# A change to a kernel

A Trainium2 kernel in Tile for eight cores. Each change is traced through the code before it is run; then its result is given, and at the end why.

## The inputs

From the reference program:

~~~python
kernel_name = 'mk_decoder_postln_d1_seqx_r4_33bc7c'
~~~

The reference program's inputs, by name, type and shape, before any split over the cores:

~~~text
x: bfloat16 [16, 256, 256]
ctx_2048: bfloat16 [16, 77, 512]
L0_attn_Wqkv: bfloat16 [256, 768]
L0_attn_Wproj: bfloat16 [256, 256]
L0_attn_bproj: bfloat16 [256]
L0_xattn_w_qkv: bfloat16 [768, 256]
L0_xattn_w_proj: bfloat16 [256, 256]
L0_xattn_b_proj: bfloat16 [256]
L0_ffn_router_w: bfloat16 [8, 256]
L0_ffn_router_b: bfloat16 [8]
L0_ffn_gate_w: bfloat16 [8, 1024, 256]
L0_ffn_up_w: bfloat16 [8, 1024, 256]
L0_ffn_down_w: bfloat16 [8, 256, 1024]
~~~

## The kernel

This version passes the check below.

~~~python
import contextlib
import concourse.bass as bass
import concourse.tile as tile
from concourse import mybir
from concourse.libnrt import PhysicalAddress, get_dma_mask_from_physical, logical_to_physical_core_id
FP32 = mybir.dt.float32
BF16 = mybir.dt.bfloat16
U32 = mybir.dt.uint32
AF = mybir.ActivationFunctionType
ALU = mybir.AluOpType
AX = mybir.AxisListType
B = 2
N = 256
C = 256
H = 16
D = 16
NC = 77
T = 4
E = 8
F = 1024
CAP = 96
MAIN = 64
REM = 32
EPS = 1e-5
NEG = -1e30
GROUPS = [list(range(8))]
def input_shard_spec():
    all8 = ("core_a", "core_b", "hbm")
    return {
        "x": (all8, None, None),
        "ctx_2048": (all8, None, None),
        "L0_ffn_gate_w": (all8, None, None),
        "L0_ffn_up_w": (all8, None, None),
        "L0_ffn_down_w": (all8, None, None),
    }
def first_bits(mask, n):
    out = 0
    for _ in range(n):
        low = mask & -mask
        assert low, "too few engines"
        out |= low
        mask ^= low
    return out
def bc(ap, pos, n):
    v = ap.unsqueeze(pos)
    shape = list(v.shape)
    shape[pos] = n
    return v.to_broadcast(shape)
def kernel(tc, ins, outs):
    nc = tc.nc
    ins = {k: v[tuple(slice(None) for _ in v.shape)] for k, v in ins.items()}
    x, ctx = ins["x"], ins["ctx_2048"]
    out = outs[0][:, :, :]
    wqkv, wproj, bproj = ins["L0_attn_Wqkv"], ins["L0_attn_Wproj"], ins["L0_attn_bproj"]
    wqkv2, wproj2, bproj2 = ins["L0_xattn_w_qkv"], ins["L0_xattn_w_proj"], ins["L0_xattn_b_proj"]
    rw, rb = ins["L0_ffn_router_w"], ins["L0_ffn_router_b"]
    gw, uw, dw = ins["L0_ffn_gate_w"], ins["L0_ffn_up_w"], ins["L0_ffn_down_w"]
    with contextlib.ExitStack() as ctxs, tc.sbuf_pool(name="sb", bufs=1) as sb, tc.psum_pool(name="ps", bufs=1) as ps, \
         tc.manual_schedule(engines={mybir.EngineType.PE, mybir.EngineType.Activation}):
        def tl(name, shape, dt=BF16, tag=None, bufs=1):
            return sb.tile(shape, dt, name=name, tag=tag or name, bufs=bufs)
        def bank(tag, shape, dt=FP32):
            return ps.tile(shape, dt, name=tag, tag=tag, bufs={"sc": 2, "av": 2, "m": 2}[tag])
        queue = []
        now = [0]
        def later(n, fn):
            queue.append((now[0] + n, len(queue), fn))
        def tick():
            now[0] += 1
            while True:
                due = [q for q in queue if q[0] <= now[0]]
                if not due:
                    return
                q = min(due, key=lambda q: q[:2])
                queue.remove(q)
                q[2]()
        def flush():
            while queue:
                tick()
        x_sb = [tl(f"x_sb{b}", [128, 2, C]) for b in range(B)]
        w_qkv = tl("w_qkv", [128, 2, 768])
        nc.sync.dma_start(x_sb[0][:], x[0].rearrange("(u p) c -> p u c", p=128))
        nc.scalar.dma_start(w_qkv[:], wqkv.rearrange("(k p) c -> p k c", p=128))
        nc.sync.dma_start(x_sb[1][:], x[1].rearrange("(u p) c -> p u c", p=128))
        raw = tl("raw", [128, 6144])
        gw_n = raw[:, 0:2048].rearrange("p (k c) -> p k c", c=C)
        uw_n = raw[:, 2048:4096].rearrange("p (k c) -> p k c", c=C)
        dw_n = raw[:, 4096:6144].rearrange("p (k c) -> p k c", c=F)
        nc.sync.dma_start(gw_n, gw.rearrange("e (k p) c -> p (e k) c", p=128))
        nc.scalar.dma_start(uw_n, uw.rearrange("e (k p) c -> p (e k) c", p=128))
        nc.sync.dma_start(dw_n, dw.rearrange("e (k p) c -> p (e k) c", p=128))
        w_proj = tl("w_proj", [128, 2, C])
        nc.scalar.dma_start(w_proj[:], wproj.rearrange("(k p) c -> p k c", p=128))
        bp_bc = tl("bp_bc", [128, C])
        nc.sync.dma_start(bp_bc[:], bproj.partition_broadcast(128))
        w2_n = tl("w2_n", [128, 6, C])
        nc.sync.dma_start(w2_n[:], wqkv2.rearrange("(k p) c -> p k c", p=128))
        ctx_sb = tl("ctx_sb", [NC, B, 512])
        nc.sync.dma_start(ctx_sb[:], ctx.rearrange("b m c -> m b c"))
        wp2_n = tl("wp2_n", [128, 2, C])
        nc.sync.dma_start(wp2_n[:], wproj2.rearrange("(k p) c -> p k c", p=128))
        bp2_bc = tl("bp2_bc", [128, C])
        nc.sync.dma_start(bp2_bc[:], bproj2.partition_broadcast(128))
        rw_n = tl("rw_n", [E, C])
        nc.sync.dma_start(rw_n[:], rw)
        rb_n = tl("rb_n", [1, E])
        nc.sync.dma_start(rb_n[:], rb.unsqueeze(0))
        ones = tl("ones", [128, 128])
        nc.vector.memset(ones[:], 1.0)
        warm = bank("av", [128, 512])
        for _ in range(20):
            nc.tensor.matmul(warm[:, 0:128], ones[:], ones[:], start=True, stop=True)
        ident = tl("ident", [128, 128])
        nc.gpsimd.affine_select(out=ident[:], in_=ones[:], pattern=[[-1, 128]], compare_op=ALU.is_equal,
                                fill=0.0, base=0, channel_multiplier=1)
        hmask = tl("hmask", [128, 8, 64])
        nc.gpsimd.memset(hmask[:], 1.0)
        nc.gpsimd.affine_select(out=hmask[:], in_=hmask[:], pattern=[[-16, 8], [0, 64]], compare_op=ALU.is_ge,
                                fill=0.0, base=0, channel_multiplier=1)
        nc.gpsimd.affine_select(out=hmask[:], in_=hmask[:], pattern=[[16, 8], [0, 64]], compare_op=ALU.is_ge,
                                fill=0.0, base=15, channel_multiplier=-1)
        identf = tl("identf", [128, 128], FP32)
        nc.gpsimd.tensor_copy(identf[:], ident[:])
        neghalf = tl("neghalf", [128, 1], FP32)
        nc.gpsimd.memset(neghalf[:], -0.5)
        KS = [0, 56, 120, 176]
        band = tl("band", [80, 4, 64])
        nc.gpsimd.memset(band[:], 0.0)
        for j in range(4):
            off = KS[j] - 64 * j
            nc.gpsimd.affine_select(out=band[:, j, :], in_=band[:, j, :], pattern=[[1, 64]], compare_op=ALU.is_ge,
                                    fill=NEG, base=8 - off, channel_multiplier=-1)
            nc.gpsimd.affine_select(out=band[:, j, :], in_=band[:, j, :], pattern=[[-1, 64]], compare_op=ALU.is_ge,
                                    fill=NEG, base=8 + off, channel_multiplier=1)
        v1 = [tl(f"v1{b}", [80, 4, H, 17]) for b in range(B)]
        v2 = [tl(f"v2{b}", [128, 2, H, 17]) for b in range(B)]
        ve = tl("ve", [NC, B, H, 17])
        for t_ in (v1[0], v1[1], v2[0], v2[1], ve):
            nc.gpsimd.memset(t_[:].rearrange("p a h e -> p (a h) e")[:, :, 16:17], 1.0)
        upper = tl("upper", [128, 128])
        nc.gpsimd.affine_select(out=upper[:], in_=ones[:], pattern=[[1, 128]], compare_op=ALU.is_gt,
                                fill=0.0, base=0, channel_multiplier=-1)
        iota_e = tl("iota_e", [128, E], FP32)
        nc.gpsimd.iota(iota_e[:], pattern=[[1, E]], base=0, channel_multiplier=0, allow_small_or_imprecise_dtypes=True)
        iota_s = tl("iota_s", [128, CAP])
        nc.gpsimd.iota(iota_s[:], pattern=[[1, CAP]], base=1, channel_multiplier=0, allow_small_or_imprecise_dtypes=True)
        x1b = [tl(f"x1b{b}", [128, 2, C], FP32) for b in range(B)]
        x1h = [tl(f"x1h{b}", [128, 2, C]) for b in range(B)]
        x2h = [tl(f"x2h{b}", [128, 2, C], tag=f"x1h{b}") for b in range(B)]
        x2l = [tl(f"x2l{b}", [128, 2, C]) for b in range(B)]
        w_gu = tl("w_gu", [128, E, 4096])
        early = tl("early", [128, E * 2048], tag="w_dn")
        w_mine = tl("w_mine", [128, 6144])
        w2T = tl("w2T", [128, 2, 768])
        wp2T = tl("wp2T", [128, 2, C])
        rwT = tl("rwT", [128, 2, E], FP32)
        keT = tl("keT", [128, 2, B, NC])
        def ln_stats(src):
            st = tl("st", [128, 6], FP32, bufs=4)
            nc.vector.bn_stats(st[:], src)
            mv = tl("mv", [128, 2], FP32, bufs=4)
            nc.vector.bn_aggr(mv[:], st[:])
            rs = tl("rs", [128, 1], FP32, bufs=4)
            nc.vector.tensor_scalar_add(rs[:], mv[:, 1:2], EPS)
            nc.gpsimd.tensor_tensor(rs[:], rs[:], neghalf[:], op=ALU.pow)
            return mv[:, 0:1], rs[:]
        def normalise(eng, dst, src, mr):
            eng.tensor_scalar(dst, src, mr[0], mr[1], op0=ALU.subtract, op1=ALU.mult)
        def broadcast(dst, src):
            with tc.collective(replica_groups=GROUPS, shared_outs=[dst], sems=1) as cc:
                (recv,) = cc.sems
                inc = cc.remote_dma_broadcast_einops(dst, src, remote_sem=recv, repeat="R p f -> S p R f")
                cc.wait_inc(recv, inc, acquire=[dst])
        def to_rank0(cc, sem, dst, src):
            for arm in tc.SwitchCoreId([mybir.EngineType.Pool]):
                rank = arm.logical % 8
                root = logical_to_physical_core_id(arm.logical - rank, arm.node_id_4)
                pa = PhysicalAddress.from_phys(root, node_id=arm.node_id_4)
                mask = first_bits(get_dma_mask_from_physical(int(arm) % 128, root), 8)
                cc.remote_dma(dst[:, rank], src, remote_sem=sem, pid=pa.pnc, routing_id=pa.rid, dma_engine_mask=mask)
                if rank == 0:
                    cc.wait_inc(sem, 64, acquire=[dst])
        weight_tiles = {}
        def weights():
            for wi, wn in enumerate((gw_n, uw_n)):
                for k in range(2):
                    pt = bank("m", [128, 1024], BF16)
                    for f in range(8):
                        nc.tensor.transpose(pt[:, f * 128:(f + 1) * 128], wn[:, f, k * 128:(k + 1) * 128], ident[:])
                    dst = w_mine[:, wi * 2048 + k * 1024: wi * 2048 + (k + 1) * 1024]
                    (nc.scalar.copy if k else nc.vector.tensor_copy)(dst, pt[:])
                    yield
            broadcast(w_gu[:], w_mine[:, 0:4096])
            for g in range(2):
                pt = bank("m", [128, 1024], BF16)
                for f4 in range(4):
                    f = g * 4 + f4
                    for k in range(2):
                        nc.tensor.transpose(pt[:, f4 * 256 + k * 128: f4 * 256 + (k + 1) * 128],
                                            dw_n[:, k, f * 128:(f + 1) * 128], ident[:])
                dst = w_mine[:, 4096 + g * 1024: 4096 + (g + 1) * 1024]
                (nc.scalar.copy if g else nc.vector.tensor_copy)(dst, pt[:])
                yield
            w_dn = weight_tiles["dn"] = tl("w_dn", [128, E, 2048])
            broadcast(w_dn[:], w_mine[:, 4096:6144])
            yield
        def setup2():
            for b in range(B):
                nc.gpsimd.tensor_copy(ve[:, b, :, 0:16], ctx_sb[:, b, 256:512].rearrange("m (h d) -> m h d", d=16))
            for k in range(2):
                pt = bank("m", [128, 1024], BF16)
                for m in range(6):
                    nc.tensor.transpose(pt[:, m * 128:(m + 1) * 128], w2_n[:, m, k * 128:(k + 1) * 128], ident[:])
                (nc.scalar.copy if k else nc.vector.tensor_copy)(w2T[:, k, :], pt[:, 0:768])
                yield
            pt = bank("m", [128, 1024], BF16)
            for k in range(2):
                for m in range(2):
                    nc.tensor.transpose(pt[:, k * 256 + m * 128:k * 256 + (m + 1) * 128], wp2_n[:, m, k * 128:(k + 1) * 128], ident[:])
                nc.tensor.transpose(pt[:, 512 + k * 8:512 + k * 8 + 8], rw_n[:, k * 128:(k + 1) * 128], ident[0:E, 0:E])
            nc.vector.tensor_copy(wp2T[:].rearrange("p k c -> p (k c)"), pt[:, 0:512])
            nc.vector.tensor_copy(rwT[:].rearrange("p k c -> p (k c)"), pt[:, 512:528])
            yield
            pt = bank("m", [128, 1024], BF16)
            for a in range(2):
                for b in range(B):
                    o = (a * 2 + b) * 128
                    nc.tensor.transpose(pt[:, o:o + NC], ctx_sb[:, b, a * 128:(a + 1) * 128], ident[0:NC, 0:NC])
            ptv = pt[:, 0:512].rearrange("p (a b m) -> p a b m", a=2, b=2)[:, :, :, 0:NC]
            nc.vector.tensor_copy(keT[:], ptv)
            yield
        def to_T(src):
            xT = tl("xT", [128, 2, 256], bufs=2)
            pt = bank("m", [128, 2, 2, 128], BF16)
            for k in range(2):
                for u in range(2):
                    nc.tensor.transpose(pt[:, k, u, :], src[:, u, k * 128:(k + 1) * 128], ident[:])
            nc.vector.tensor_copy(xT[:], pt[:].rearrange("p k u t -> p k (u t)"))
            return xT
        def project_q(xT, w):
            q = tl("q", [128, 2, 256], bufs=2)
            pq = bank("m", [128, 2, 256])
            for a in range(2):
                for k in range(2):
                    nc.tensor.matmul(pq[:, a, :], w[:, k, a * 128:(a + 1) * 128], xT[:, k, :], start=k == 0, stop=k == 1)
            nc.scalar.copy(q[:], pq[:])
            return q
        def per_head(q, b, late=None):
            qm_t = tl("qm", [128, 4096]) if b == 0 else late if late is not None else tl("qm1", [128, 6144], tag="raw")
            qm = qm_t[:, 0:4096].rearrange("p (a h q) -> p a h q", a=2, h=8)
            for a in range(2):
                nc.vector.tensor_mul(qm[:, a].rearrange("p h (r q) -> p h r q", r=4),
                                     bc(q[:, a, :].rearrange("p (r q) -> p r q", r=4), 1, 8), bc(hmask[:], 2, 4))
            return qm
        def project_k(xT, w):
            kT = tl("kT", [128, 2, 256], bufs=2)
            pq = bank("m", [128, 2, 256])
            for a in range(2):
                for k in range(2):
                    nc.tensor.matmul(pq[:, a, :], w[:, k, 256 + a * 128:256 + (a + 1) * 128], xT[:, k, :], start=k == 0, stop=k == 1)
            nc.scalar.copy(kT[:], pq[:])
            return kT
        def attn_tail(av, w, resid, done):
            avv = av[:, 0:H * 17].rearrange("p (h e) -> p h e", e=17)
            rc = tl("rc", [128, H], FP32, bufs=4)
            nc.vector.reciprocal(rc[:], avv[:, :, 16])
            ao = tl("ao", [128, H, 16], bufs=2)
            nc.vector.tensor_mul(ao[:], avv[:, :, 0:16], bc(rc[:], 2, 16))
            def step2():
                pt = bank("m", [128, 2, 128], BF16)
                for k in range(2):
                    nc.tensor.transpose(pt[:, k, :], ao[:].rearrange("p h d -> p (h d)")[:, k * 128:(k + 1) * 128], ident[:])
                aoT = tl("aoT", [128, 2, 128], bufs=2)
                (nc.vector.tensor_copy if w is wp2T else nc.scalar.copy)(aoT[:], pt[:])
                def step3():
                    pp = bank("m", [128, C])
                    for k in range(2):
                        nc.tensor.matmul(pp[:], aoT[:, k, :], w[:, k, :], start=k == 0, stop=k == 1)
                    y = tl("y", [128, C], FP32, bufs=2)
                    nc.vector.tensor_add(y[:], pp[:], resid)
                    done(y, ln_stats(y[:]))
                later(1, step3)
            later(1, step2)
        def p1_proj(b, st):
            for u in range(2):
                nc.gpsimd.tensor_add(x1b[b][:, u, :], x_sb[b][:, u, :], bp_bc[:])
            xT = to_T(x_sb[b])
            yield
            q = project_q(xT, w_qkv)
            if b:
                st["q_all"] = q
            else:
                st["q"] = per_head(q, b)
            yield
            st["k"] = project_k(xT, w_qkv)
            yield
            for jp in range(2):
                pv = bank("m", [128, 2, 256])
                for j2 in range(2):
                    c0 = KS[jp * 2 + j2]
                    for k in range(2):
                        nc.tensor.matmul(pv[0:80, j2, :], xT[:, k, c0:c0 + 80], w_qkv[:, k, 512:768], start=k == 0, stop=k == 1)
                (nc.vector.tensor_copy if jp else nc.scalar.copy)(
                    v1[b][:, 2 * jp:2 * jp + 2, :, 0:16], pv[0:80].rearrange("p j (h d) -> p j h d", d=16))
                yield
        def p1_attn(b, st):
            qT, kT = st["q"], st["k"]
            for jp in range(2):
                cell = {}
                for blk in range(2):
                    sc = bank("sc", [128, 2, 8, 64])
                    for j2 in range(2):
                        j = jp * 2 + j2
                        nc.tensor.matmul(sc[0:80, j2], kT[:, blk, KS[j]:KS[j] + 80], qT[:, blk, :, 64 * j:64 * j + 64],
                                         start=True, stop=False)
                        nc.tensor.matmul(sc[0:80, j2], ident[0:80, 0:80], bc(band[:, j, :], 1, 8), start=False, stop=True)
                    pT = tl("pT", [128, 1024], bufs=3)
                    pv = pT[0:80].rearrange("p (j h q) -> p j h q", j=2, h=8)
                    nc.scalar.activation(pv, sc[0:80], AF.Exp, scale=0.25)
                    def do_av(blk=blk, pv=pv, jp=jp, cell=cell):
                        if blk == 0:
                            cell["av"] = bank("av", [128, 512])
                        av = cell["av"]
                        for h8 in range(8):
                            h = blk * 8 + h8
                            for j2 in range(2):
                                nc.tensor.matmul(av[64 * j2:64 * j2 + 64, h * 17:(h + 1) * 17], pv[:, j2, h8, :],
                                                 v1[b][:, jp * 2 + j2, h, :], start=True, stop=True, tile_position=(0, 64 * j2))
                        if blk == 1:
                            def done(y, mr, u=jp):
                                normalise(nc.vector, x1h[b][:, u, :], y[:], mr)
                                normalise(nc.vector, x1b[b][:, u, :], y[:], mr)
                                nc.gpsimd.tensor_add(x1b[b][:, u, :], x1b[b][:, u, :], bp2_bc[:])
                            attn_tail(av, w_proj, x1b[b][:, jp, :], done)
                    later(2, do_av)
                    tick()
                    yield
        def p2_proj(b, st):
            x1T = to_T(x1h[b])
            yield
            st["q"] = per_head(project_q(x1T, w2T), b)
            yield
            st["k"] = project_k(x1T, w2T)
            yield
            pv = bank("m", [128, 2, 256])
            for u in range(2):
                for k in range(2):
                    nc.tensor.matmul(pv[:, u, :], x1T[:, k, u * 128:(u + 1) * 128], w2T[:, k, 512:768], start=k == 0, stop=k == 1)
            nc.vector.tensor_copy(v2[b][:, :, :, 0:16], pv[:].rearrange("p u (h d) -> p u h d", d=16))
            yield
        def p2_attn(b, st):
            qT, kT = st["q"], st["k"]
            cell = {}
            first = [True, True]
            for kb in range(3):
                kp = NC if kb == 0 else 128
                for blk in range(2):
                    for hh in range(2):
                        sc = bank("sc", [128, 4, 256])
                        lhs = keT[:, blk, b, :] if kb == 0 else kT[:, blk, (kb - 1) * 128:kb * 128]
                        for h2 in range(2):
                            h0 = hh * 4 + h2 * 2
                            nc.tensor.matmul(sc[0:kp, 2 * h2:2 * h2 + 2, :], lhs, qT[:, blk, h0:h0 + 2, :], start=True, stop=True)
                        pT = tl("pT", [128, 1024], bufs=3)
                        nc.scalar.activation(pT[0:kp], sc[0:kp].rearrange("p h q -> p (h q)"), AF.Exp, scale=0.25)
                        def do_av(kb=kb, kp=kp, blk=blk, hh=hh, pT=pT):
                            if not cell:
                                cell["av"] = [bank("av", [128, 512]) for _ in range(2)]
                            for h4 in range(4):
                                h = blk * 8 + hh * 4 + h4
                                vv = ve[:, b, h, :] if kb == 0 else v2[b][:, kb - 1, h, :]
                                for u in range(2):
                                    o = h4 * 256 + u * 128
                                    nc.tensor.matmul(cell["av"][u][:, h * 17:(h + 1) * 17], pT[0:kp, o:o + 128], vv,
                                                     start=first[u], stop=kb == 2, skip_group_check=True)
                                    first[u] = False
                            if kb == 2 and blk == 1 and hh == 1:
                                for u in range(2):
                                    def done(y, mr, u=u):
                                        x2f = tl("x2f", [128, C], FP32, bufs=2)
                                        st["x2f", u] = x2f
                                        normalise(nc.vector, x2f[:], y[:], mr)
                                        nc.gpsimd.tensor_copy(x2h[b][:, u, :], x2f[:])
                                        nc.gpsimd.tensor_sub(x2l[b][:, u, :], x2f[:], x2h[b][:, u, :])
                                    attn_tail(cell["av"][u], wp2T, x1b[b][:, u, :], done)
                        later(2, do_av)
                        tick()
                        yield
        def route(b, st):
            pt = bank("m", [128, 2, 2, 128])
            for u in range(2):
                for k in range(2):
                    nc.tensor.transpose(pt[:, u, k, :], s2[b]["x2f", u][:, k * 128:(k + 1) * 128], identf[:])
            x2T = tl("x2T", [128, 2, 2, 128], FP32)
            (nc.scalar.copy if b else nc.vector.tensor_copy)(x2T[:], pt[:])
            yield
            lgp = bank("m", [128, 2, E])
            for u in range(2):
                nc.tensor.matmul(lgp[:, u, :], ones[0:1, :], rb_n[:], start=True, stop=False)
                for k in range(2):
                    nc.tensor.matmul(lgp[:, u, :], x2T[:, u, k, :], rwT[:, k, :], start=False, stop=k == 1)
            m8 = tl("m8", [128, 2, 8], FP32)
            i8 = tl("i8", [128, 2, 8], U32)
            for u in range(2):
                nc.vector.max(m8[:, u, :], lgp[:, u, :])
                nc.vector.max_index(i8[:, u, :], m8[:, u, :], lgp[:, u, :])
            oh = tl("oh", [128, 2, 2, E], FP32)
            nc.vector.tensor_tensor(oh[:], bc(bc(iota_e[:], 1, 2), 1, 2), bc(i8[:, :, 0:2], 3, E), op=ALU.is_equal)
            oh1, oh2 = oh[:, :, 0, :], oh[:, :, 1, :]
            A = tl("A", [128, 2, E])
            nc.vector.tensor_add(A[:], oh1, oh2)
            yield
            pos = bank("m", [128, 2, E])
            nc.tensor.matmul(pos[:], upper[:], A[:], start=True, stop=False, skip_group_check=True)
            nc.tensor.matmul(pos[:, 1, :], ones[:], A[:, 0, :], start=False, stop=True, skip_group_check=True)
            posm = tl("posm", [128, 2, E])
            nc.vector.scalar_tensor_tensor(posm[:], pos[:], 1.0, A[:], op0=ALU.add, op1=ALU.mult)
            P_t = tl("P_t", [128, 2, 768], tag="w_qkv")
            Pm = P_t[:, :, 0:512].rearrange("p u (e s) -> p u e s", e=E)
            Pr = P_t[:, :, 512:768].rearrange("p u (e s) -> p u e s", e=E)
            for u in range(2):
                nc.vector.tensor_tensor(Pm[:, u], bc(iota_s[:, 0:MAIN], 1, E), bc(posm[:, u, :], 2, MAIN), op=ALU.is_equal)
                nc.vector.tensor_tensor(Pr[:, u], bc(iota_s[:, MAIN:CAP], 1, E), bc(posm[:, u, :], 2, REM), op=ALU.is_equal)
            d = tl("d", [128, 2], FP32)
            nc.gpsimd.tensor_sub(d[:], m8[:, :, 0], m8[:, :, 1])
            th = tl("th", [128, 2], FP32)
            nc.scalar.activation(th[:], d[:], AF.Tanh, scale=0.5)
            gate = tl("gate", [128, 2, E], FP32)
            nc.gpsimd.tensor_sub(gate[:], oh1, oh2)
            nc.gpsimd.tensor_mul(gate[:], gate[:], bc(th[:], 2, E))
            nc.gpsimd.tensor_add(gate[:], gate[:], A[:])
            gateb = tl("gateb", [128, 2, E])
            nc.gpsimd.tensor_scalar_mul(gateb[:], gate[:], 0.5)
            G_t = tl("G_t", [128, 6, C], tag="w2_n")
            G_v = G_t[:].rearrange("p a c -> p (a c)").rearrange("p (u f) -> p u f", u=2)
            Gm = G_v[:, :, 0:512].rearrange("p u (e s) -> p u e s", e=E)
            Gr = G_v[:, :, 512:768].rearrange("p u (e s) -> p u e s", e=E)
            for u in range(2):
                nc.gpsimd.tensor_mul(Gm[:, u], Pm[:, u], bc(gateb[:, u, :], 2, MAIN))
                nc.gpsimd.tensor_mul(Gr[:, u], Pr[:, u], bc(gateb[:, u, :], 2, REM))
            st["G"] = Gm, Gr
            yield
            xg = tl("xg", [128, 2, E, CAP], bufs=2)
            st["xg"] = xg
            for P, n, s0 in ((Pm, MAIN, 0), (Pr, REM, MAIN)):
                for k in range(2):
                    px = bank("m", [128, E, n])
                    for u in range(2):
                        nc.tensor.matmul(px[:], x2h[b][:, u, k * 128:(k + 1) * 128], P[:, u].rearrange("p e s -> p (e s)"),
                                         start=u == 0, stop=u == 1)
                    (nc.vector.tensor_copy if k else nc.scalar.copy)(xg[:, k, :, s0:s0 + n], px[:])
                    yield
        def weights_T(b, st):
            Gm, Gr = st["G"]
            WT_t = tl("WT", [128, 2, 768], tag="WT" if b else "w2T")
            WT = WT_t[:].rearrange("p a c -> p (a c)").rearrange("p (a c) -> p a c", c=256)
            st["WT"] = WT
            for c in range(6):
                pt = bank("m", [128, 256], BF16)
                for u in range(2):
                    src = Gm[:, u, 2 * c:2 * c + 2, :] if c < 4 else Gr[:, u, 4 * (c - 4):4 * (c - 4) + 4, :]
                    nc.tensor.transpose(pt[:, u * 128:(u + 1) * 128], src.rearrange("p e s -> p (e s)"), ident[:])
                (nc.scalar.copy if b else nc.vector.tensor_copy)(WT[:, c, :], pt[:])
                yield
        def ffn(b, st):
            xg = st["xg"]
            cell = {}
            hts = {}
            def scatter(c, ysb, last):
                if not cell:
                    acc = cell["acc"] = bank("av", [128, 2, C])
                    for s, src in enumerate((x2h[b], x2l[b])):
                        nc.tensor.matmul(acc[:].rearrange("p u c -> p (u c)"), ident[:], src[:].rearrange("p u c -> p (u c)"),
                                         start=s == 0, stop=False, skip_group_check=True)
                for u in range(2):
                    nc.tensor.matmul(cell["acc"][:, u, :], st["WT"][:, c, u * 128:(u + 1) * 128], ysb[:],
                                     start=False, stop=last, skip_group_check=True)
            def down(c):
                es = [2 * c, 2 * c + 1] if c < 4 else range(4 * (c - 4), 4 * (c - 4) + 4)
                s0, n = (0, MAIN) if c < 4 else (MAIN, REM)
                yp = bank("m", [128, C])
                for f in range(8):
                    for q, e in enumerate(es):
                        nc.tensor.matmul(yp[n * q:n * q + n, :], hts[e][:, f, s0:s0 + n],
                                         weight_tiles["dn"][:, e, f * 256:(f + 1) * 256],
                                         start=f == 0, stop=f == 7, tile_position=(0, n * q), skip_group_check=True)
                ysb = tl("ysb", [128, C], bufs=2)
                nc.scalar.copy(ysb[:], yp[:])
                later(1, lambda: scatter(c, ysb, c == 5))
            for e in range(E):
                hT = tl("hT", [128, 8, CAP], bufs=6)
                hts[e] = hT
                for f2 in range(2):
                    gu = bank("sc", [128, 2, 512])
                    guv = gu[:, :, 0:4 * CAP].rearrange("p w (q s) -> p w q s", q=4)
                    for w in range(2):
                        for q in range(4):
                            f = f2 * 4 + q
                            for k in range(2):
                                o = w * 2048 + k * 1024 + f * 128
                                nc.tensor.matmul(guv[:, w, q, :], w_gu[:, e, o:o + 128], xg[:, k, e, :], start=k == 0, stop=k == 1)
                    sg = tl("sg", [128, 4, CAP], bufs=2)
                    nc.scalar.activation(sg[:], guv[:, 0], AF.Silu)
                    nc.vector.tensor_mul(hT[:, 4 * f2:4 * f2 + 4, :], sg[:], guv[:, 1])
                    if f2 == 1 and e % 2:
                        later(2, lambda c=e // 2: down(c))
                    if f2 == 1 and e % 4 == 3:
                        later(3, lambda c=4 + e // 4: down(c))
                    tick()
                    yield
            st["cell"] = cell
        def landing(b, st):
            ev_t = tl(f"every{b}", [128, 6144], tag="raw" if b == 0 else "w_mine")
            st["ev"] = ev = ev_t[:, 0:16 * C].rearrange("p (r f) -> p r f", r=8)
            nc.gpsimd.memset(ev, 0.0)
        def finish(b, st):
            acc = st["cell"]["acc"]
            res = tl("res", [128, 2, C], tag=f"x_sb{b}")
            for u in range(2):
                mr = ln_stats(acc[:, u, :])
                normalise(nc.vector, res[:, u, :], acc[:, u, :], mr)
            ev = st["ev"]
            to_rank0(home, home.sems[b], ev, res[:].rearrange("p t c -> p (t c)"))
            ov = out.rearrange("(r b) (u p) c -> b u p r c", b=2, p=128)
            ev4 = ev.rearrange("p r (t c) -> p r t c", c=C)
            for u in range(2):
                (nc.scalar if b and u else nc.sync).dma_start(ov[b, u], ev4[:, :, u, :])
            yield
        s1, s2, s3 = [{}, {}], [{}, {}], [{}, {}]
        def idle(n):
            for _ in range(n):
                yield
        def take(g, n):
            for _ in range(n):
                next(g)
                yield
        def pairs(g):
            for _ in g:
                next(g, None)
                yield
        def chain(*gs):
            for g in gs:
                yield from g
        def interleave(main, side, per=1):
            for _ in main:
                for _ in range(per):
                    next(side, None)
            for _ in side:
                pass
        def run(g, ticks=False):
            for _ in g:
                if ticks:
                    tick()
        run(p1_proj(0, s1[0]))
        wt = weights()
        interleave(p1_attn(0, s1[0]), take(wt, 4))
        run(p1_proj(1, s1[1]), ticks=True)
        s1[1]["q"] = per_head(s1[1]["q_all"], 1, early)
        a1 = p1_attn(1, s1[1])
        interleave(a1, chain(setup2(), wt), 2)
        run(p2_proj(0, s2[0]))
        interleave(p2_attn(0, s2[0]), chain(idle(8), p2_proj(1, s2[1])))
        r0, r1 = route(0, s3[0]), route(1, s3[1])
        interleave(p2_attn(1, s2[1]), chain(idle(6), take(r0, 3)))
        dummy = tl("dummy", [128, 1], FP32)
        nc.scalar.activation(dummy[:], neghalf[:], AF.Silu)
        run(r0)
        w0, w1 = weights_T(0, s3[0]), weights_T(1, s3[1])
        for b in range(B):
            landing(b, s3[b])
        home = ctxs.enter_context(tc.collective(replica_groups=GROUPS, shared_outs=[s3[0]["ev"], s3[1]["ev"]], sems=2))
        interleave(ffn(0, s3[0]), chain(idle(3), pairs(w0), idle(2), take(r1, 2), idle(1), take(r1, 1), idle(1), pairs(r1)))
        interleave(ffn(1, s3[1]), chain(pairs(w1), idle(2), finish(0, s3[0])))
        flush()
        run(finish(1, s3[1]))
        ctxs.close()
~~~

## The check

Each version is built for the chip and then run in the instruction-level simulator with its race detector on. The run must end, and the outputs must be finite and agree with the reference within bounds. A version can fail by a data race, a semaphore race, a deadlock, NaN or inf, wrong values, a read of memory that it has not written, or a refusal by the build. The simulator fills memory that was never written with NaN and refuses most reads of bytes that still belong to an earlier tile. Tile gives a tile its slot at its first write; tiles of one tag take their slots in the order in which the code first writes them, while other ready work may be reordered; a deadlock over slots is found when the kernel is built.

## Change 1, to the kernel above

~~~diff
--- before.py
+++ after.py
@@ -23,6 +23,7 @@
 REM = 32
 EPS = 1e-5
 NEG = -1e30
+RC_MIN, RC_MAX = 1e-25, 1e25
 GROUPS = [list(range(8))]
 def input_shard_spec():
     all8 = ("core_a", "core_b", "hbm")
@@ -132,7 +133,7 @@
                                     fill=NEG, base=8 - off, channel_multiplier=-1)
             nc.gpsimd.affine_select(out=band[:, j, :], in_=band[:, j, :], pattern=[[-1, 64]], compare_op=ALU.is_ge,
                                     fill=NEG, base=8 + off, channel_multiplier=1)
-        v1 = [tl(f"v1{b}", [80, 4, H, 17]) for b in range(B)]
+        v1 = [tl(f"v1{b}", [128, 4, H, 17]) for b in range(B)]
         v2 = [tl(f"v2{b}", [128, 2, H, 17]) for b in range(B)]
         ve = tl("ve", [NC, B, H, 17])
         for t_ in (v1[0], v1[1], v2[0], v2[1], ve):
@@ -252,20 +253,22 @@
                 nc.vector.tensor_mul(qm[:, a].rearrange("p h (r q) -> p h r q", r=4),
                                      bc(q[:, a, :].rearrange("p (r q) -> p r q", r=4), 1, 8), bc(hmask[:], 2, 4))
             return qm
-        def project_k(xT, w):
-            kT = tl("kT", [128, 2, 256], bufs=2)
+        def project_k(xT, w, kT=None):
+            kT = kT or tl("kT", [128, 2, 256], bufs=2)
             pq = bank("m", [128, 2, 256])
             for a in range(2):
                 for k in range(2):
                     nc.tensor.matmul(pq[:, a, :], w[:, k, 256 + a * 128:256 + (a + 1) * 128], xT[:, k, :], start=k == 0, stop=k == 1)
             nc.scalar.copy(kT[:], pq[:])
             return kT
-        def attn_tail(av, w, resid, done):
+        rcs = [tl(f"rcs{b}", [128, 4, H], FP32) for b in range(B)]
+        def attn_tail(av, rc, w, resid, done):
             avv = av[:, 0:H * 17].rearrange("p (h e) -> p h e", e=17)
-            rc = tl("rc", [128, H], FP32, bufs=4)
-            nc.vector.reciprocal(rc[:], avv[:, :, 16])
+            nc.vector.reciprocal(rc, avv[:, :, 16])
             ao = tl("ao", [128, H, 16], bufs=2)
-            nc.vector.tensor_mul(ao[:], avv[:, :, 0:16], bc(rc[:], 2, 16))
+            nc.vector.tensor_mul(ao[:], avv[:, :, 0:16], bc(rc, 2, 16))
+            tail_rest(ao, w, resid, done, later)
+        def tail_rest(ao, w, resid, done, lag):
             def step2():
                 pt = bank("m", [128, 2, 128], BF16)
                 for k in range(2):
@@ -279,8 +282,20 @@
                     y = tl("y", [128, C], FP32, bufs=2)
                     nc.vector.tensor_add(y[:], pp[:], resid)
                     done(y, ln_stats(y[:]))
-                later(1, step3)
-            later(1, step2)
+                lag(1, step3)
+            lag(1, step2)
+        x2f = [[None, None], [None, None]]
+        def x1_done(b, u, dst, y, mr):
+            normalise(nc.vector, dst[:, u, :], y[:], mr)
+            normalise(nc.vector, x1b[b][:, u, :], y[:], mr)
+            nc.gpsimd.tensor_add(x1b[b][:, u, :], x1b[b][:, u, :], bp2_bc[:])
+        def x2_done(b, u, y, mr):
+            if x2f[b][u] is None:
+                x2f[b][u] = tl("x2f", [128, C], FP32, bufs=2)
+            f = x2f[b][u]
+            normalise(nc.vector, f[:], y[:], mr)
+            nc.gpsimd.tensor_copy(x2h[b][:, u, :], f[:])
+            nc.gpsimd.tensor_sub(x2l[b][:, u, :], f[:], x2h[b][:, u, :])
         def p1_proj(b, st):
             for u in range(2):
                 nc.gpsimd.tensor_add(x1b[b][:, u, :], x_sb[b][:, u, :], bp_bc[:])
@@ -301,7 +316,7 @@
                     for k in range(2):
                         nc.tensor.matmul(pv[0:80, j2, :], xT[:, k, c0:c0 + 80], w_qkv[:, k, 512:768], start=k == 0, stop=k == 1)
                 (nc.vector.tensor_copy if jp else nc.scalar.copy)(
-                    v1[b][:, 2 * jp:2 * jp + 2, :, 0:16], pv[0:80].rearrange("p j (h d) -> p j h d", d=16))
+                    v1[b][0:80, 2 * jp:2 * jp + 2, :, 0:16], pv[0:80].rearrange("p j (h d) -> p j h d", d=16))
                 yield
         def p1_attn(b, st):
             qT, kT = st["q"], st["k"]
@@ -325,13 +340,9 @@
                             h = blk * 8 + h8
                             for j2 in range(2):
                                 nc.tensor.matmul(av[64 * j2:64 * j2 + 64, h * 17:(h + 1) * 17], pv[:, j2, h8, :],
-                                                 v1[b][:, jp * 2 + j2, h, :], start=True, stop=True, tile_position=(0, 64 * j2))
+                                                 v1[b][0:80, jp * 2 + j2, h, :], start=True, stop=True, tile_position=(0, 64 * j2))
                         if blk == 1:
-                            def done(y, mr, u=jp):
-                                normalise(nc.vector, x1h[b][:, u, :], y[:], mr)
-                                normalise(nc.vector, x1b[b][:, u, :], y[:], mr)
-                                nc.gpsimd.tensor_add(x1b[b][:, u, :], x1b[b][:, u, :], bp2_bc[:])
-                            attn_tail(av, w_proj, x1b[b][:, jp, :], done)
+                            attn_tail(av, rcs[b][:, jp, :], w_proj, x1b[b][:, jp, :], lambda y, mr, u=jp: x1_done(b, u, x1h[b], y, mr))
                     later(2, do_av)
                     tick()
                     yield
@@ -376,21 +387,97 @@
                                     first[u] = False
                             if kb == 2 and blk == 1 and hh == 1:
                                 for u in range(2):
-                                    def done(y, mr, u=u):
-                                        x2f = tl("x2f", [128, C], FP32, bufs=2)
-                                        st["x2f", u] = x2f
-                                        normalise(nc.vector, x2f[:], y[:], mr)
-                                        nc.gpsimd.tensor_copy(x2h[b][:, u, :], x2f[:])
-                                        nc.gpsimd.tensor_sub(x2l[b][:, u, :], x2f[:], x2h[b][:, u, :])
-                                    attn_tail(cell["av"][u], wp2T, x1b[b][:, u, :], done)
+                                    attn_tail(cell["av"][u], rcs[b][:, 2 + u, :], wp2T, x1b[b][:, u, :], lambda y, mr, u=u: x2_done(b, u, y, mr))
                         later(2, do_av)
                         tick()
                         yield
+        def guard(b):
+            rc = rcs[b][:].rearrange("p a h -> p (a h)")
+            ge = tl("rc_ge", [128, 64], FP32)
+            nc.vector.tensor_scalar(ge[:], rc, RC_MIN, None, op0=ALU.is_ge)
+            ok = tl("rc_ok", [128, 64])
+            nc.vector.scalar_tensor_tensor(ok[:], rc, RC_MAX, ge[:], op0=ALU.is_le, op1=ALU.mult)
+            pk = bank("m", [128, 64])
+            nc.tensor.matmul(pk[0:1, :], ones[:, 0:1], ok[:], start=True, stop=True)
+            n_ok = tl("n_ok", [1, 1], mybir.dt.int32)
+            nc.vector.tensor_reduce(n_ok[:], pk[0:1, :], axis=AX.X, op=ALU.min)
+            yield
+            flag = nc.values_load(n_ok[0:1, 0:1], min_val=0, max_val=128)
+            with tc.If(flag < 128):
+                true_max(b)
+            yield
+        def true_max(b):
+            now_ = lambda n, fn: fn()
+            tag, bufs = ("pT", 3) if b else ("hT", 6)
+            width = {"pT": 1024, "hT": 768}[tag]
+            def scratch(name, cols, dt):
+                t = tl(name, [128, width // (2 if dt == FP32 else 1)], dt, tag=tag, bufs=bufs)
+                return t[:, 0:cols]
+            def heads(kT, qm, u, ctx, mask):
+                ao = tl("ao", [128, H, 16], bufs=2)
+                nk = 256 + (NC if ctx else 0)
+                chunks = [(0, 128), (128, 128)] + ([(256, NC)] if ctx else [])
+                for blk in range(2):
+                    with tc.For_i(0, 8) as h:
+                        sc = bank("sc", [128, 512])
+                        lhs = qm[:, blk, bass.ds(h, 1), u * 128:(u + 1) * 128].rearrange("p o q -> p (o q)")
+                        nc.tensor.matmul(sc[:, 0:256], lhs, kT[:, blk, :], start=True, stop=True)
+                        if ctx:
+                            nc.tensor.matmul(sc[:, 256:nk], lhs, keT[:, blk, b, :], start=True, stop=True)
+                        s_sb = scratch("s_sb", nk, FP32)
+                        if mask is None:
+                            nc.vector.tensor_copy(s_sb, sc[:, 0:nk])
+                        else:
+                            nc.vector.tensor_add(s_sb, sc[:, 0:nk], mask[:, u, :])
+                        mx = tl("mx", [128, 1], FP32)
+                        nc.vector.tensor_reduce(mx[:], s_sb, axis=AX.X, op=ALU.max)
+                        nc.vector.tensor_scalar_mul(mx[:], mx[:], -0.25)
+                        p_sb = scratch("p_sb", nk, BF16)
+                        nc.scalar.activation(p_sb, s_sb, AF.Exp, bias=mx[:], scale=0.25)
+                        pt = bank("m", [128, 3, 128], BF16)
+                        for i, (c0, n) in enumerate(chunks):
+                            nc.tensor.transpose(pt[0:n, i, :], p_sb[:, c0:c0 + n], ident[:])
+                        pT = scratch("p_T", 384, BF16).rearrange("p (i q) -> p i q", i=3)
+                        nc.vector.tensor_copy(pT[:, 0:2, :], pt[:, 0:2, :])
+                        if ctx:
+                            nc.vector.tensor_copy(pT[0:NC, 2, :], pt[0:NC, 2, :])
+                        ov = bank("m", [128, 17])
+                        for i, (c0, n) in enumerate(chunks):
+                            vs = v2[b][:, i] if i < 2 else ve[:, b]
+                            nc.tensor.matmul(ov[:], pT[0:n, i, :], vs[0:n, bass.ds(h + blk * 8, 1), :].rearrange("p o d -> p (o d)"),
+                                             start=i == 0, stop=i == len(chunks) - 1)
+                        ri = tl("ri", [128, 1], FP32)
+                        nc.vector.reciprocal(ri[:], ov[:, 16:17])
+                        nc.vector.tensor_scalar_mul(ao[:, bass.ds(h + blk * 8, 1), :].rearrange("p o d -> p (o d)"), ov[:, 0:16], ri[:])
+                return ao
+            def attention(src, w, w_out, ctx, mask, done):
+                xT = to_T(src)
+                qm = per_head(project_q(xT, w), 0)
+                project_k(xT, w, kT)
+                pv = bank("m", [128, 2, 256])
+                for u in range(2):
+                    for k in range(2):
+                        nc.tensor.matmul(pv[:, u, :], xT[:, k, u * 128:(u + 1) * 128], w[:, k, 512:768], start=k == 0, stop=k == 1)
+                nc.vector.tensor_copy(v2[b][:, :, :, 0:16], pv[:].rearrange("p u (h d) -> p u h d", d=16))
+                for u in range(2):
+                    ao = heads(kT, qm, u, ctx, mask)
+                    tail_rest(ao, w_out, x1b[b][:, u, :], lambda y, mr, u=u: done(u, y, mr), now_)
+            kT = tl("kT", [128, 2, 256], bufs=2)
+            mask = tl("bandq", [128, 2, 256], FP32, tag="x2T")
+            nc.gpsimd.memset(mask[:], 0.0)
+            for u in range(2):
+                nc.gpsimd.affine_select(out=mask[:, u, :], in_=mask[:, u, :], pattern=[[1, 256]], compare_op=ALU.is_ge,
+                                        fill=NEG, base=8 - 128 * u, channel_multiplier=-1)
+                nc.gpsimd.affine_select(out=mask[:, u, :], in_=mask[:, u, :], pattern=[[-1, 256]], compare_op=ALU.is_ge,
+                                        fill=NEG, base=8 + 128 * u, channel_multiplier=1)
+                nc.gpsimd.tensor_add(x1b[b][:, u, :], x_sb[b][:, u, :], bp_bc[:])
+            attention(x_sb[b], w_qkv, w_proj, False, mask, lambda u, y, mr: x1_done(b, u, x2h[b], y, mr))
+            attention(x2h[b], w2T, wp2T, True, None, lambda u, y, mr: x2_done(b, u, y, mr))
         def route(b, st):
             pt = bank("m", [128, 2, 2, 128])
             for u in range(2):
                 for k in range(2):
-                    nc.tensor.transpose(pt[:, u, k, :], s2[b]["x2f", u][:, k * 128:(k + 1) * 128], identf[:])
+                    nc.tensor.transpose(pt[:, u, k, :], x2f[b][u][:, k * 128:(k + 1) * 128], identf[:])
             x2T = tl("x2T", [128, 2, 2, 128], FP32)
             (nc.scalar.copy if b else nc.vector.tensor_copy)(x2T[:], pt[:])
             yield
@@ -410,22 +497,30 @@
             A = tl("A", [128, 2, E])
             nc.vector.tensor_add(A[:], oh1, oh2)
             yield
-            pos = bank("m", [128, 2, E])
-            nc.tensor.matmul(pos[:], upper[:], A[:], start=True, stop=False, skip_group_check=True)
+            pos_t = bank("m", [128, 4, E])
+            pos = pos_t[:, 0:2, :]
+            nc.tensor.matmul(pos, upper[:], A[:], start=True, stop=False, skip_group_check=True)
             nc.tensor.matmul(pos[:, 1, :], ones[:], A[:, 0, :], start=False, stop=True, skip_group_check=True)
-            posm = tl("posm", [128, 2, E])
-            nc.vector.scalar_tensor_tensor(posm[:], pos[:], 1.0, A[:], op0=ALU.add, op1=ALU.mult)
-            P_t = tl("P_t", [128, 2, 768], tag="w_qkv")
-            Pm = P_t[:, :, 0:512].rearrange("p u (e s) -> p u e s", e=E)
-            Pr = P_t[:, :, 512:768].rearrange("p u (e s) -> p u e s", e=E)
+            for u in range(2):
+                nc.tensor.matmul(pos_t[0:1, 2, :], ones[:, 0:1], A[:, u, :], start=u == 0, stop=u == 1, skip_group_check=True)
+            posm = tl("posm", [128, 2, E], bufs=2)
+            nc.vector.scalar_tensor_tensor(posm[:], pos, 1.0, A[:], op0=ALU.add, op1=ALU.mult)
+            Pm_t = tl("Pm_t", [128, 4, H, 17], tag="v10")
+            Pr_t = tl("Pr_t", [128, 4, H, 17], tag="v11")
+            Pm = Pm_t[:].rearrange("p a h d -> p (a h d)")[:, 0:1024].rearrange("p (u e s) -> p u e s", u=2, e=E)
+            Pr = Pr_t[:].rearrange("p a h d -> p (a h d)")[:, 0:512].rearrange("p (u e s) -> p u e s", u=2, e=E)
             for u in range(2):
                 nc.vector.tensor_tensor(Pm[:, u], bc(iota_s[:, 0:MAIN], 1, E), bc(posm[:, u, :], 2, MAIN), op=ALU.is_equal)
                 nc.vector.tensor_tensor(Pr[:, u], bc(iota_s[:, MAIN:CAP], 1, E), bc(posm[:, u, :], 2, REM), op=ALU.is_equal)
+            cnt = tl("cnt", [1, E + 1], mybir.dt.int32, bufs=2)
+            nc.vector.tensor_copy(cnt[:, 0:E], pos_t[0:1, 2, :])
+            nc.vector.tensor_reduce(cnt[:, E:E + 1], pos_t[0:1, 2, :], axis=AX.X, op=ALU.max)
+            st["cnt"], st["posm"] = cnt, posm
             d = tl("d", [128, 2], FP32)
             nc.gpsimd.tensor_sub(d[:], m8[:, :, 0], m8[:, :, 1])
             th = tl("th", [128, 2], FP32)
             nc.scalar.activation(th[:], d[:], AF.Tanh, scale=0.5)
-            gate = tl("gate", [128, 2, E], FP32)
+            gate = st["gate"] = tl("gate", [128, 2, E], FP32, bufs=2)
             nc.gpsimd.tensor_sub(gate[:], oh1, oh2)
             nc.gpsimd.tensor_mul(gate[:], gate[:], bc(th[:], 2, E))
             nc.gpsimd.tensor_add(gate[:], gate[:], A[:])
@@ -452,15 +547,20 @@
                     yield
         def weights_T(b, st):
             Gm, Gr = st["G"]
-            WT_t = tl("WT", [128, 2, 768], tag="WT" if b else "w2T")
-            WT = WT_t[:].rearrange("p a c -> p (a c)").rearrange("p (a c) -> p a c", c=256)
-            st["WT"] = WT
+            if b:
+                WT_t = tl("WT", [128, 6, 256])
+                WTc = [WT_t[:, c, :] for c in range(6)]
+            else:
+                WTm = tl("WTm", [128, 4, 256], tag="x1b0")
+                WTr = tl("WTr", [128, 2, 256], tag="xT", bufs=2)
+                WTc = [WTm[:, c, :] for c in range(4)] + [WTr[:, c, :] for c in range(2)]
+            st["WT"] = WTc
             for c in range(6):
                 pt = bank("m", [128, 256], BF16)
                 for u in range(2):
                     src = Gm[:, u, 2 * c:2 * c + 2, :] if c < 4 else Gr[:, u, 4 * (c - 4):4 * (c - 4) + 4, :]
                     nc.tensor.transpose(pt[:, u * 128:(u + 1) * 128], src.rearrange("p e s -> p (e s)"), ident[:])
-                (nc.scalar.copy if b else nc.vector.tensor_copy)(WT[:, c, :], pt[:])
+                (nc.scalar.copy if b else nc.vector.tensor_copy)(WTc[c], pt[:])
                 yield
         def ffn(b, st):
             xg = st["xg"]
@@ -473,7 +573,7 @@
                         nc.tensor.matmul(acc[:].rearrange("p u c -> p (u c)"), ident[:], src[:].rearrange("p u c -> p (u c)"),
                                          start=s == 0, stop=False, skip_group_check=True)
                 for u in range(2):
-                    nc.tensor.matmul(cell["acc"][:, u, :], st["WT"][:, c, u * 128:(u + 1) * 128], ysb[:],
+                    nc.tensor.matmul(cell["acc"][:, u, :], st["WT"][c][:, u * 128:(u + 1) * 128], ysb[:],
                                      start=False, stop=last, skip_group_check=True)
             def down(c):
                 es = [2 * c, 2 * c + 1] if c < 4 else range(4 * (c - 4), 4 * (c - 4) + 4)
@@ -487,7 +587,45 @@
                 ysb = tl("ysb", [128, C], bufs=2)
                 nc.scalar.copy(ysb[:], yp[:])
                 later(1, lambda: scatter(c, ysb, c == 5))
+            def overflow():
+                most = nc.values_load(st["cnt"][0:1, E:E + 1], min_val=0, max_val=N)
+                with tc.If(most > CAP):
+                    xT = to_T(x2h[b])
+                    with tc.For_i(0, E) as e:
+                        n = nc.values_load(st["cnt"][0:1, bass.ds(e, 1)], min_val=0, max_val=N)
+                        with tc.If(n > CAP):
+                            hO_t = tl("hO", [128, 4096], tag="qm")
+                            hO = hO_t[:, 0:2048].rearrange("p (f t) -> p f t", f=8)
+                            for f2 in range(4):
+                                gu = bank("sc", [128, 2, 2, 256])
+                                for w in range(2):
+                                    for q in range(2):
+                                        for k in range(2):
+                                            o = w * 2048 + k * 1024 + (f2 * 2 + q) * 128
+                                            nc.tensor.matmul(gu[:, w, q, :], w_gu[:, bass.ds(e, 1), o:o + 128].rearrange("p o f -> p (o f)"),
+                                                             xT[:, k, :], start=k == 0, stop=k == 1)
+                                sg = tl("sgO", [128, 1024], tag="pT", bufs=3)
+                                sv = sg[:, 0:512].rearrange("p (q t) -> p q t", q=2)
+                                nc.scalar.activation(sv, gu[:, 0], AF.Silu)
+                                nc.vector.tensor_mul(hO[:, 2 * f2:2 * f2 + 2, :], sv, gu[:, 1])
+                            for u in range(2):
+                                yp = bank("m", [128, C])
+                                for f in range(8):
+                                    nc.tensor.matmul(yp[:], hO[:, f, u * 128:(u + 1) * 128],
+                                                     weight_tiles["dn"][:, bass.ds(e, 1), f * 256:(f + 1) * 256].rearrange("p o c -> p (o c)"),
+                                                     start=f == 0, stop=f == 7)
+                                yo = tl("yO", [128, 1024], tag="pT", bufs=3)
+                                nc.scalar.copy(yo[:, 0:C], yp[:])
+                                go = tl("go", [128, 1], FP32)
+                                nc.vector.tensor_scalar(go[:], st["posm"][:, u, bass.ds(e, 1)], float(CAP), 0.5, op0=ALU.is_gt, op1=ALU.mult)
+                                nc.vector.tensor_mul(go[:], go[:], st["gate"][:, u, bass.ds(e, 1)])
+                                dg = tl("dg", [128, 1024], tag="pT", bufs=3)
+                                nc.vector.tensor_scalar_mul(dg[:, 0:128], ident[:], go[:])
+                                nc.tensor.matmul(cell["acc"][:, u, :], dg[:, 0:128], yo[:, 0:C], start=False, stop=False,
+                                                 skip_group_check=True)
             for e in range(E):
+                if e == 6:
+                    overflow()
                 hT = tl("hT", [128, 8, CAP], bufs=6)
                 hts[e] = hT
                 for f2 in range(2):
@@ -560,8 +698,9 @@
         interleave(a1, chain(setup2(), wt), 2)
         run(p2_proj(0, s2[0]))
         interleave(p2_attn(0, s2[0]), chain(idle(8), p2_proj(1, s2[1])))
+        g0, g1 = guard(0), guard(1)
         r0, r1 = route(0, s3[0]), route(1, s3[1])
-        interleave(p2_attn(1, s2[1]), chain(idle(6), take(r0, 3)))
+        interleave(p2_attn(1, s2[1]), chain(idle(5), take(g0, 2), take(r0, 3)))
         dummy = tl("dummy", [128, 1], FP32)
         nc.scalar.activation(dummy[:], neghalf[:], AF.Silu)
         run(r0)
@@ -569,7 +708,7 @@
         for b in range(B):
             landing(b, s3[b])
         home = ctxs.enter_context(tc.collective(replica_groups=GROUPS, shared_outs=[s3[0]["ev"], s3[1]["ev"]], sems=2))
-        interleave(ffn(0, s3[0]), chain(idle(3), pairs(w0), idle(2), take(r1, 2), idle(1), take(r1, 1), idle(1), pairs(r1)))
+        interleave(ffn(0, s3[0]), chain(idle(3), pairs(w0), idle(1), take(g1, 2), take(r1, 2), idle(1), take(r1, 1), idle(1), pairs(r1)))
         interleave(ffn(1, s3[1]), chain(pairs(w1), idle(2), finish(0, s3[0])))
         flush()
         run(finish(1, s3[1]))
~~~

### Trace

**Step 1. Hunks.**
- Constants `RC_MIN`, `RC_MAX`.
- `v1[b]` grows from 80 to 128 partitions.
- `project_k` takes an optional `kT`; `rcs[b]` [128,4,16] FP32 replaces tag `rc`.
- `attn_tail` splits off `tail_rest`; `x1_done`, `x2_done` and the list `x2f` replace local closures.
- v1 accesses gain `[0:80]`.
- `guard` and `true_max` are new: tags `rc_ge`, `rc_ok`, `n_ok`, `mx`, `ri`, plus, among others, borrowed `hT`/`pT`, `qm`, `kT`, `xT`, `x2T`, and banks `sc`, `m`.
- `route`: `pos_t` has a count row; Pm/Pr move from `w_qkv` to `v10`/`v11`; `cnt`, `posm` and `gate` get two slots.
- `weights_T(0)` moves from `w2T` to `x1b0` and one `xT` slot.
- `overflow` is added in `ffn` at `e == 6`.
- The final interleaves gain `g0`, `g1`.

**Step 2. SBUF space.** The old tags, padded to 32 bytes, add up as follows. Inputs `x_sb` to `rb_n` give 26144. Constants, v1, v2, ve and iotas bring 36832. x1b, x1h and x2l bring 45024; w_gu 110560; w_dn 143328; w_mine 155616; w2T, wp2T, rwT and keT 160416. Statistics make 160800, xT and q 164896, qm 173088, kT 175136, rc 175392. ao, aoT and y make 179488, pT 185632, x2f and x2T 189728, small route tiles 190208, xg 196352, WT 199424, ysb 200448, hT 209664, sg and dummy 211232.

The additions are rcs 512, rc_ge 256, rc_ok 128, n_ok, mx, ri and go 128, posm 32, cnt 128 and gate 64, which is 1248. Removing rc takes 256. The total is 212224. The Trainium skill's SBUF page gives about 208 KiB usable. The margin is about 600 bytes, so it fits on that figure. Wider v1 adds partitions, not bytes.

**Step 3. When does guard 0 read `rcs[0]`?** p2_attn(0)'s last `later(2, do_av)` is followed by one tick, so it fires at trip 1 of p2_attn(1); step2 is trip 2, and step3 with x2_done is trip 3. `idle(5), take(g0, 2)` puts guard's reads after trip 6 and its If after trip 7. Columns 0..1 come from p1 and 2..3 from trip 1. All 64 columns are written. `r0` starts after trip 8, reading x2f after any rewrite.

**Step 4. Guard 1.** Trip 1 of ffn(0) runs the last do_av of batch 1 and trip 3 its x2_done. idle(3) covers trips 1–3, pairs(w0) 4–6, idle 7, g1 8–9, r1 10 onward. Order holds again. The x2f slots of batch 0 were read by r0's first step at trip 8 of p2_attn(1), so batch 1 can take them.

**Step 5. Guard arithmetic.** `ok` is 0 or 1, and the ones column sums 128 partitions to 128, exact in FP32. The minimum is written as int32 128; `flag < 128` is false for ordinary inputs. min and max do not accumulate. VectorE reads PSUM and writes SBUF, which is legal. n_ok is written before `values_load`.

**Step 6. Does the count matmul spoil `pos`?** `pos_t[0:1, 2, :]` with start at u=0 clears the written bits of that bank in quadrant 0. The PSUM page says bits are cleared, not data, and both pos matmuls precede it on PE. Its u=1 matmul finds its own columns' bits set and adds. pos and the counts are both right.

**Step 7. Pm and Pr in `v10`/`v11`.** A slot holds 4·16·17 = 1088 elements; 1024 and 512 are used. v1[0] and v1[1] were last read in the p1 attention, which is complete before r0. Route 1 rewrites them after route 0's px matmuls and Gm/Gr products, all traced earlier. `w_qkv` therefore survives for `true_max(1)`, and w2T likewise.

**Step 8. WTm in `x1b0`.** Both are 2048 bytes. x1b[0]'s last accesses are step3 at trip 3 and true_max(0) at trip 7 of p2_attn(1). WTm starts at trip 4 of ffn(0). No overlap remains.

**Step 9. Can WTr starve `xT`?** WTr is first written at trip 6 of ffn(0) and is read by scatter(5), which fires in ffn(1). Meanwhile true_max(1) writes two xT tiles and overflow(0) a third. One slot remains. Each xT's last reader is traced before the next xT is written: in `attention` the V projection ends it before the second `to_T`. A free-pool allocator reuses the single slot; only strict rotation would make the second xT wait for scatter(5). Slots are given at the first write from the free ones, so no cycle forms.

**Step 10. Other borrowed tags.** true_max(0) runs while p2_attn(1) has pT tiles pending; it takes `hT`, unused then, width 768: s_sb 256 or 333 of 384 FP32 columns. true_max(1) runs while hT is held; it takes pT, whose users ended at trip 1. `qm` is free of p2_attn(0); p2_attn(1)'s q lies in `raw`. `kT` has the second slot. `bandq` equals x2T's 2048 bytes and precedes that batch's x2T. Banks `sc` and `m` are each finished before the next side step.

**Step 11. Overflow.** At trip 13, `cell["acc"]` exists: down(0) comes from trip 4 by `later(2)` and its scatter one tick later. `st["cnt"]` for batch 0 was set in r0, for batch 1 in r1. `most` at or below 96 skips the block; the constants 96 of capacity carry the base version, so the drawn inputs do not reach it. If taken, `posm > 96` selects the missing tokens, 0.5·gate scales them, and the accumulating matmul adds without start.

**Step 12. Control flow.** Guard 1's and overflow's Ifs and loops lie inside the open `home` collective, but its remote writes start in `finish`. The untaken branches touch no remote semaphore. How the builder treats an If there or beside `tc.manual_schedule`, and a tile in `kT or tl(...)`, is not in the printed lines.

**Step 13. Weighing.** No certain fault was found. The riskiest new access is WTr holding an `xT` slot across true_max(1) and overflow(0); it is closed by the sequential uses inside `attention` and by `bufs=2`. Space is second, with about 600 bytes left. The forecast is a pass, with residual risk of a build-time slot deadlock or refusal.

Verdict before the run: it passes the check (chance of passing: 72 in 100).

### Result

The version deadlocked.

~~~text
concourse.bass_interp.DeadlockException: Deadlock detected!
Tile xT_1978 (needed by I-1960, BassTileConditionalBlock from kernel.py::406) is waiting for a slot of tag 'xT' (without tag= or offset=, a tile's tag is its name) of pool 'sb' (bufs=2); only 1 of that tag's slots is held (by WTr_1767), but this control-flow block can't start until as many are free as its body uses.
If the tiles on a line above must be live at the same time, raise bufs= for their tag or give some of them another tag.
Core 0, ins I-2393, InstMatmult from kernel.py::639 deadlocked waiting for instruction I-2021, InstMatmult from kernel.py::424 to start in instruction I-2393
Core 0, ins I-2393, InstMatmult from kernel.py::639 deadlocked waiting for instruction I-2106, InstMatmult from kernel.py::424 to start in instruction I-2393
Core 0, ins I-2393, InstMatmult from kernel.py::639 deadlocked waiting for instruction I-1960, BassTileConditionalBlock from kernel.py::406 to start in instruction I-2393
Core 0, ins I-2394, InstMatmult from kernel.py::639 deadlocked waiting for instruction I-2021, InstMatmult from /op
~~~

## Trying a fix

The message says that the conditional at line 406, guard's `with tc.If(flag < 128)`, cannot start: tag `xT` has two slots, `WTr_1767` holds one, and the block needs as many free as its body uses. `true_max(1)` calls `to_T` twice, so it needs both, even though the uses are sequential. `weights_T(0)` fills `WTr` before `take(g1, 2)`, and its last reader is `scatter(5)` in ffn(1), behind the block in the fixed PE order. The gate/up matmul I-2393 at line 639 waits for that block and its score matmuls at line 424. The change's `tag="xT", bufs=2` on `WTr` set this off. `WTr` needs 1024 bytes from a tag that no later block uses. `wp2_n` is exactly that size and dead after setup2; a new tag would exceed the trace's margin of about 600 bytes.

~~~diff
--- before.py
+++ after.py
@@ -553,5 +553,5 @@
             else:
                 WTm = tl("WTm", [128, 4, 256], tag="x1b0")
-                WTr = tl("WTr", [128, 2, 256], tag="xT", bufs=2)
+                WTr = tl("WTr", [128, 2, 256], tag="wp2_n")
                 WTc = [WTm[:, c, :] for c in range(4)] + [WTr[:, c, :] for c in range(2)]
             st["WT"] = WTc
~~~

Both `xT` slots are free when guard 1's block starts, and overflow needs only one. `wp2_n` was last read by the setup2 transposes, long before `WTr` is written, and both tiles are [128, 2, 256] BF16, so the space total stays the same. The other tags of `true_max(1)` appear free at that point, and `kT` is requested once. The remaining risk is a later fault hidden by this deadlock, in overflow or its control flow beside the open collective. Chance of passing: 82 in 100.

The patched version passed the check.

The run confirms that moving `WTr` off tag `xT` removes the deadlock, and no second fault appeared behind it; the patched version was not run on a chip. The patch cures the fault for the check: `wp2_n` is dead after `setup2`, so it gives up neither space nor overlap, and keeps every part of the change. The drawn inputs likely take neither `true_max` nor `overflow`, so their values stay unproven. No other place needs the same mend.

## Why change 1 failed

The deciding rule, as the message puts it for this block: a control-flow block can't start until as many of the tag's slots are free as its body uses, so reuse inside the body of `true_max(1)` does not help it start. Before the change there was no If, and batch 0's transposed weights lay in `w2T`, apart from `xT`. `true_max(0)` escapes because `WTr` is not yet written at its place in the order.

On a chip. The build stops while the instructions are being ordered, so no program exists and nothing reaches a chip.

The trace in hindsight. Step 9 went wrong. It found the place, with `WTr` held until scatter(5) and two `xT` tiles in `true_max(1)`, then closed it: "A free-pool allocator reuses the single slot; only strict rotation would make the second xT wait for scatter(5)". That assumed that one free slot is enough for an If whose body uses two in turn, as it is in straight code. An If is scheduled as one discrete unit.

What the print showed: two `to_T` calls under one `tc.If`, `bufs=2`, one slot lent to `WTr`, and a PE in manual order. `WTr`'s readers come at ffn(0) trip 11 and ffn(1) trip 3, and the If at ffn(0) trip 9.

Step 13 repeats the false closure ("closed by the sequential uses inside `attention` and by `bufs=2`"). Step 10 checked the borrowed tags mostly by lifetimes and did not ask what a block needs on entry. Step 12 left the handling of an If open, and that was the deciding question. The trip counts of steps 3 and 4 hold, and the patched version keeps them.

To carry over. When a tile is moved into a tag that the body of a control-flow block also uses, compare the slots free at the block's entry with those the body uses, not with its peak of live tiles. Check whether the holder's last reader stands after the block on an engine kept in code order.
